# A change to a kernel

A Trainium2 kernel in raw Bass for eight cores. Each change is traced through the code before it is run; then its result is given, and at the end why.

## The inputs

From the reference program:

~~~python
kernel_name = 'mk_seq_postln_d1_jaxref_2048_bd54ba'
def setup_inputs(seed: int = 0):
    np.random.seed(seed)
    _w = jnp.asarray
    def _L0_attn_setup():
        import jax, jax.numpy as jnp
        import numpy as np
        B, T, D = (4, 2048, 2048)
        HS, NH, NG = (128, 16, 4)
        R = NH // NG
        key = jax.random.key(seed)
        ks = jax.random.split(key, 8)
        s = 0.02
        return {'x': jax.random.normal(ks[0], (B, T, D), dtype=jnp.float32), 'WQ': jax.random.normal(ks[1], (HS * NH, D), dtype=jnp.float32) * s, 'bQ': jax.random.normal(ks[2], (HS * NH,), dtype=jnp.float32) * s, 'WK': jax.random.normal(ks[3], (HS * NG, D), dtype=jnp.float32) * s, 'bK': jax.random.normal(ks[4], (HS * NG,), dtype=jnp.float32) * s, 'WV': jax.random.normal(ks[5], (HS * NG, D), dtype=jnp.float32) * s, 'bV': jax.random.normal(ks[6], (HS * NG,), dtype=jnp.float32) * s, 'proj': jax.random.normal(ks[7], (HS * NH, D), dtype=jnp.float32) * s}
    _L0_attn_in = _L0_attn_setup()
    def _L0_ffn_setup():
        import jax, jax.numpy as jnp
        import numpy as np
        HIDDEN = 2048
        INTER = 5632
        B, S = (2, 2048)
        def _ternary(key, shape):
            return jax.random.randint(key, shape, -1, 2).astype(jnp.float32)
        key = jax.random.key(seed)
        ks = jax.random.split(key, 7)
        x = jax.random.normal(ks[0], (B, S, HIDDEN), dtype=jnp.float32)
        gate_w = _ternary(ks[1], (INTER, HIDDEN))
        up_w = _ternary(ks[2], (INTER, HIDDEN))
        down_w = _ternary(ks[3], (HIDDEN, INTER))
        gate_s = jax.random.uniform(ks[4], (INTER,), minval=0.01, maxval=0.1, dtype=jnp.float32)
        up_s = jax.random.uniform(ks[5], (INTER,), minval=0.01, maxval=0.1, dtype=jnp.float32)
        down_s = jax.random.uniform(ks[6], (HIDDEN,), minval=0.01, maxval=0.1, dtype=jnp.float32)
        return {'x': x, 'gate_w': gate_w, 'up_w': up_w, 'down_w': down_w, 'gate_s': gate_s, 'up_s': up_s, 'down_s': down_s}
    _L0_ffn_in = _L0_ffn_setup()
    _d = {
        "L0_attn_x": _L0_attn_in["x"],
        "L0_attn_WQ": _L0_attn_in["WQ"],
        "L0_attn_bQ": _L0_attn_in["bQ"],
        "L0_attn_WK": _L0_attn_in["WK"],
        "L0_attn_bK": _L0_attn_in["bK"],
        "L0_attn_WV": _L0_attn_in["WV"],
        "L0_attn_bV": _L0_attn_in["bV"],
        "L0_attn_proj": _L0_attn_in["proj"],
        "L0_ffn_gate_w": _L0_ffn_in["gate_w"],
        "L0_ffn_up_w": _L0_ffn_in["up_w"],
        "L0_ffn_down_w": _L0_ffn_in["down_w"],
        "L0_ffn_gate_s": _L0_ffn_in["gate_s"],
        "L0_ffn_up_s": _L0_ffn_in["up_s"],
        "L0_ffn_down_s": _L0_ffn_in["down_s"],
    }
    _x0 = _d["L0_attn_x"]
    _d["L0_attn_x"] = jax.random.normal(jax.random.fold_in(jax.random.key(seed), 1), (2, 4096, 2048), dtype=_x0.dtype)
    del _x0
    return _d
~~~

## The kernel

This version passes the check below. Parts that the changes do not touch are left out, as marked.

~~~python
import math
import numpy as np
import ml_dtypes
import concourse.bass as bass
import concourse.mybir as mybir
from concourse.bass_utils import run_bass_kernel_spmd
F32 = mybir.dt.float32
BF16 = mybir.dt.bfloat16
AF = mybir.ActivationFunctionType
OP = mybir.AluOpType
AX = mybir.AxisListType
D = 2048
CT = 16
DQ = 512
T = 4096
NQ = 1024
NT = 8
IT = 44
HI = 6
# ... lines 20 to 24 left out
class Prog:
# ... lines 26 to 36 left out
    def op(self, eng, fn, waits=(), inc=True):
        name = self.sem(self.own[eng]) if inc else None
        self.q[eng].append((fn, [w for w in waits if w is not None], name, 1))
# ... lines 40 to 43 left out
    def pe(self, fn, waits=(), inc=False):
        return self.op("tensor", fn, waits, inc)
    def ve(self, fn, waits=(), inc=True):
        return self.op("vector", fn, waits, inc)
    def se(self, fn, waits=(), inc=True):
        return self.op("scalar", fn, waits, inc)
    def dma(self, eng, fn, sem, waits=()):
        name = self.sem(sem)
        self.q[eng].append((fn, [w for w in waits if w is not None], name, 16))
        self.cnt[name] += 16
        return (name, self.cnt[name])
    def wait(self, eng, waits):
        self.q[eng].append((None, [w for w in waits if w is not None], None, 0))
    def emit(self):
        with self.nc.Block() as blk:
            for eng, items in self.q.items():
                def body(e, items=items):
                    seen = {}
                    for fn, waits, name, k in items:
                        for s, v in waits:
# ... lines 64 to 73 left out
def build_program():
# ... lines 75 to 77 left out
    xT = din("xT", [NT, 128, CT, 512])
# ... lines 79 to 81 left out
    wvd = din("wvd", [128, CT, DQ])
# ... lines 83 to 90 left out
    gsd = din("gsd", [128, IT])
    usd = din("usd", [128, IT])
    dsd = din("dsd", [1, D])
    mskd = din("mskd", [128, 512], BF16)
    idbd = din("idbd", [128, 128], BF16)
    outd = nc.dram_tensor("outd", [NQ, D], F32, kind="ExternalOutput").ap()
    x1fd = nc.dram_tensor("x1fd", [NQ, D], F32, kind="Internal").ap()
    out_r = outd.rearrange("(q p) o -> q p o", p=128)
    x1f_r = x1fd.rearrange("(q p) o -> q p o", p=128)
    x1f_c = x1fd.rearrange("(q p) o -> p q o", p=128)
    def sb(name, shape, dt, kb):
        return nc.alloc_sbuf_tensor_at(name, [128] + shape, dt, offset=BASE + int(kb * KB))
    kT = [sb("kT%d" % j, [4, 512], BF16, 80 + 8 * j) for j in range(HI)]
    vv = [sb("vv%d" % j, [4, 512], BF16, kb) for j, kb in enumerate((84, 92, 100, 108, 116, 124, 16, 20))]
    wkn = sb("wkn", [4, D], BF16, 0)
    qw = sb("qw", [CT, 256], BF16, 24)
    wk = sb("wk", [CT, DQ], BF16, 0)
    wv = sb("wv", [CT, DQ], BF16, 64)
# ... lines 109 to 115 stand in the diff
    qn = sb("qn", [DQ], BF16, 205)
    LSC = sb("lsc", [4, 512], F32, 24)
    LPP = [sb("lpp0", [4, 512], BF16, 184), sb("lpp1", [3, 512], BF16, 188)]
    LZN = sb("lzn", [512], BF16, 191)
    USC = sb("usc_", [8, 512], F32, 152)
    UPP = sb("upp", [8, 512], BF16, 184)
    UZN = sb("uzn", [512], BF16, 78)
    x1b = sb("x1b", [D], BF16, 74)
    y1 = [sb("y1%d" % i, [D], F32, kb) for i, kb in enumerate((168, 176, 152, 160))]
    pt = [sb("pt%d" % i, [4, 128], BF16, 192 + i) for i in range(4)]
    zT = [sb("zT%d" % i, [4, 128], BF16, 196 + i) for i in range(4)]
    x1T = [sb("x1T0", [CT, 512], BF16, 0), sb("x1T1", [CT, 512], BF16, 16)]
    gu = [sb("gu%d" % i, [2, CT, 128], BF16, 32 + 8 * i) for i in range(4)]
    hT = [sb("hT0", [IT, 512], BF16, 64), sb("hT1", [IT, 512], BF16, 108)]
    dT = [sb("dT%d" % i, [4, 512], BF16, 152 + 4 * i) for i in range(8)]
# ... lines 131 to 136 stand in the diff
    msk = sb("msk", [512], BF16, 204)
    o = 206.0
    def small(name, shape, dt=F32, size=4):
        nonlocal o
        t = sb(name, shape, dt, o)
        o += -(-math.prod(shape) * size // 32) * 32 / KB
        return t
    gsc = small("gsc", [IT])
    usc = small("usc", [IT])
    bkc = small("bkc", [4])
    bkh = small("bkh", [4, 2], BF16, 2)
# ... lines 148 to 151 left out
    mx = small("mx", [2, 8])
    nmx = small("nmx", [NT])
    sm = small("sm", [NT, 2])
    rec = small("rec", [NT])
    st = small("st", [2, 4, 6])
    mv = small("mv", [2, 2])
# ... lines 158 to 164 stand in the diff
    bank = [nc.alloc_psum_tensor("pb%d" % i, [128, 512], F32) for i in range(8)]
    bankb = [b[:].bitcast(BF16) for b in bank]
    P = Prog(nc)
    bf = [None] * 8
    t_wk, t_wv = [None] * CT, [None] * CT
    t_x = [[None] * CT for _ in range(NT)]
    def load_piece(dst, src, lo, hi, sem, table, waits=()):
        tk = P.dma("gpsimd", lambda e: e.dma_start(out=dst[:, lo:hi, :], in_=src[:, lo:hi, :]),
                   sem, waits)
        for ct in range(lo, hi):
# ... lines 175 to 188 stand in the diff
    const("bkc", bkc[:], bkd)
    const("bvb", bvb[:], bvr.broadcast_to([128, DQ]), [t_x[0][4]])
    const("bqr", stg[0][:], bqr.unsqueeze(0).broadcast_to([128, 4, DQ]), [t_x[1][15]])
    for nm, dst, src in (("bq16", bq16[:], bqd), ("idb", idb[:], idbd), ("msk", msk[:], mskd),
                         ("gsc", gsc[:], gsd), ("usc", usc[:], usd)):
        const(nm, dst, src)
# ... lines 195 to 198 left out
    def stage(src, table, i, dst, b, gate=None):
        tl = P.dma("sync", lambda e: e.dma_start(out=stg[b][:], in_=src), "stg%d" % b,
                   [t_stg[b], gate])
        fold_q.append((b, tl, table, i, dst))
    def fold():
        b, tl, table, i, dst = fold_q.pop(0)
        t1 = P.ve(lambda e: e.tensor_add(stg[b][:, 0:2, :], stg[b][:, 0:2, :], stg[b][:, 2:4, :]),
                  [tl])
        t_stg[b] = table[i] = P.ve(
# ... lines 208 to 210 left out
    def stage_wq(b, gate=None):
        nonlocal n_wq
        i = n_wq
        n_wq += 1
        stage(wqd[i], t_wq, i, wqs[:, i, :], b, gate)
# ... lines 216 to 221 left out
    def folds_wq(n):
        for _ in range(n):
            b = fold()
            if n_wq < CT:
                stage_wq(b)
            else:
                stage_pj(b)
    def folds_pj(n):
        for _ in range(n):
            b = fold()
            if n_pj < 16 and b < 2:
                stage_pj(b)
    t_kT = [[None] * 4 for _ in range(NT)]
    t_vv = [None] * 32
    t_own = [None] * 6
    t_qT = [None] * NT
    t_kv = [None] * NT
    def evac_k(j, dq, bk, tm):
        t_kT[j][dq] = bf[bk] = P.se(lambda e: e.activation(
            out=kT[j][:, dq, :], in_=bank[bk][:], func=AF.Identity,
            bias=bkc[:, dq:dq + 1]), [tm, t_c["bkc"]])
    def evac_v(j, sv, bk, tm):
        t_vv[j * 4 + sv] = bf[bk] = P.ve(lambda e: e.tensor_add(
# ... lines 245 to 255 stand in the diff
            tm = mm_k(j, dq, ct, bk, [t_x[j][ct], bf[bk] if ct == 0 else None], ct == CT - 1)
        evac_k(j, dq, bk, tm)
    def v_group(j, sv, bk):
        for ct in range(CT):
# ... lines 260 to 290 stand in the diff
                tm = P.pe(lambda e, ct=ct, dq=dq: e.matmul(
                    bank[dq][:], wqs[:, ct, dq * 128:(dq + 1) * 128], xown[:, ct, :],
                    start=(ct == 0), stop=(ct == CT - 1)),
                    [t_wq[ct], t_own[3], bf[dq]] if ct == 0 else [t_wq[ct]], ct == CT - 1)
                if ct == CT - 1:
                    t_qT[0] = bf[dq] = P.se(lambda e, dq=dq: e.activation(
                        out=qT[:, dq, 0:512], in_=bank[dq][:], func=AF.Identity,
                        bias=bqc[:, dq:dq + 1]), [tm, t_bqc])
        for i in range(1, 4):
            t_qT[i] = t_qT[0]
    t_qn = [None] * NT
# ... lines 302 to 308 stand in the diff
                start=(ct == 0), stop=(ct == CT - 1)),
                [bf[bk], t_wq[CT - 1], t_own[5]] if ct == 0 else (), ct == CT - 1)
        if i > 5:
            t_kv[i] = tm
        t_qn[i] = bf[bk] = P.ve(lambda e: e.tensor_add(qn[:], bank[bk][:], bqb[:]),
                                [tm, t_bqb, t_qn_free])
    def q_turn(i, bk):
        nonlocal t_qn_free
        for dq in range(4):
            tm = P.pe(lambda e, dq=dq: e.transpose(
                bankb[bk][:, dq * 128:(dq + 1) * 128], qn[:, dq * 128:(dq + 1) * 128],
                idb[:]), [bf[bk], t_qn[i], t_c["idb"]] if dq == 0 else (), dq == 3)
        t_qn_free = tm
# ... lines 322 to 343 stand in the diff
            t_bqc = P.ve(lambda e: e.tensor_reduce(bqc[:], bq16[:], axis=AX.X, op=OP.add),
                         [t_c["bq16"]])
            t_bqb = t_stg[0] = P.ve(
                lambda e: e.tensor_add(bqb[:], stg[0][:, 0, :], stg[0][:, 1, :]), [t])
            stage_wq(0)
        if j < 5:
            folds_wq([0, 3, 4, 4, 5][j])
        if j == 5:
            load_x(6, [t_kv[4], t_own[4], t_wq[14]])
            load_x(7, [t_kv[5], t_own[5]])
            t_wkn = [P.dma("gpsimd", lambda e, h=h: e.dma_start(
# ... lines 355 to 359 left out
    place = {i: m for m, i in enumerate(order)}
# ... lines 361 to 364 left out
    t_zn_free = None
    t_pt = [None] * 4
    t_zT = [None] * 4
    t_zTr = [None] * NT
    t_exp = [None] * NT
# ... lines 370 to 380 stand in the diff
                    bank[6][:, 2 * (i - HI):2 * (i - HI) + 2], qT[:, g, i * 128:(i + 1) * 128],
                    bkh[:, g, :], start=(g == 0), stop=(g == 3)),
                    [bf[6], t_bkh, t_qT[6], t_qT[7]] if i == 6 and g == 0 else (), i == 7 and g == 3)
        t_qb = bf[6] = P.ve(lambda e: e.tensor_reduce(
            qb[:], bank[6][:, 0:4].rearrange("p (i h) -> p i h", i=2), axis=AX.X, op=OP.add), [tm])
        for h in range(8):
            bk = (0, 1, 7)[h % 3]
            for d in (2 * h, 2 * h + 1):
                for g in range(4):
                    tm = P.pe(lambda e, d=d, g=g, bk=bk: e.matmul(
                        bank[bk][:, (d % 2) * 256:(d % 2 + 1) * 256],
                        wkn[:, g, d * 128:(d + 1) * 128], qT[:, g, HI * 128:NQ],
                        start=(g == 0), stop=(g == 3)),
                        [bf[bk], *t_wkn, t_qT[6], t_qT[7]] if d % 2 == 0 and g == 0 else (),
                        d % 2 == 1 and g == 3)
            dst = qw[:, 2 * h:2 * h + 2, :].rearrange("p d t -> p (d t)")
            if h % 2 == 0:
                t_a = bf[bk] = P.se(lambda e, dst=dst, bk=bk: e.activation(
                    out=dst, in_=bank[bk][:], func=AF.Copy), [tm, t_sc["l"]])
            else:
                t_b = bf[bk] = P.ve(lambda e, dst=dst, bk=bk: e.tensor_copy(dst, bank[bk][:]),
                                    [tm, t_sc["l"]])
        t_qw = t_a
        t_qw2.append(t_b)
    t_z = [None] * NT
    t_zn = [None] * NT
    t_x1b = [None] * NT
    t_xb_free = None
    t_st1 = [None] * NT
# ... lines 410 to 415 stand in the diff
    def sc_of(i):
        return (USC, "u") if i > 3 else (LSC, "l")
    def pp_of(i):
        return (UPP, "u") if i > 3 else (LPP[(3 - i) % 2], (3 - i) % 2)
    buf1 = [0, 1, 0, 1, 0, 1, 2, 3]
    def load_xq(m):
        i, b = order[m], buf1[m]
        w = [t_st1[order[m - 2]], t_x1b[order[m - 2]]] if 2 <= m < 6 else ([t_stg[b]] if m < 2 else [t_exp[4][-1]])
        t_xq[i] = P.dma("sync", lambda e: e.dma_start(out=y1[b][:], in_=xq[i]), "xq%d" % b,
                        [t for t in w if t is not None])
    def scores(i):
# ... lines 427 to 433 stand in the diff
                for dq in range(4):
                    tm = P.pe(lambda e, c=c, dq=dq, bk=bk: e.matmul(
                        bank[bk][:], qT[:, dq, i * 128:(i + 1) * 128], kT[c][:, dq, :],
                        start=(dq == 0), stop=(dq == 3 and c < i)),
                        [bf[bk], t_qT[i], t_kT[c][3]] if dq == 0 else (), dq == 3 and c < i)
# ... lines 439 to 445 stand in the diff
                tm = P.pe(lambda e, bk=bk: e.matmul(
                    bank[bk][:], idb[:], msk[:], start=False, stop=True), [t_c["msk"], t_c["idb"]], True)
            tv = bf[bk] = P.ve(lambda e, c=c, bk=bk: e.tensor_scalar(
                out=buf[:, i - c, :], in0=bank[bk][:],
                scalar1=qb[:, i - HI:i - HI + 1] if c >= HI else 0.0, scalar2=None,
                op0=OP.add, op1=OP.max, accum_out=mx[:, b, c:c + 1]),
                [tm, t_sc.get(key), t_qb if c >= HI else None])
        tn = P.ve(lambda e: e.tensor_reduce(
            nmx[:, i:i + 1], mx[:, b, 0:i + 1], axis=AX.X, op=OP.max, negate=True), [tv])
        t_nm[i] = tn
        t_last_sc[i] = tm
    def softmax(i):
        buf, key = sc_of(i)
        pb, pkey = pp_of(i)
        tn = t_nm[i]
        n = i + 1
        cuts = [(0, (n + 1) // 2, 0), ((n + 1) // 2, n, 1)] if n > 2 else [(0, n, 0)]
        te = []
        for lo, hi, h in cuts:
            te.append(P.se(lambda e, lo=lo, hi=hi, h=h: e.activation(
                out=pb[:, lo:hi, :], in_=buf[:, lo:hi, :], func=AF.Exp,
                bias=nmx[:, i:i + 1], scale=1.0, accum_out=sm[:, i, h:h + 1]), [tn, t_pp.get(pkey)]))
        t_sc[key] = te[-1]
        t_exp[i] = [te[0] if p < cuts[0][1] else te[-1] for p in range(n)]
    def turn_p(i, c):
        nonlocal nt, npt
        pb, pkey = pp_of(i)
        bk = T_BANKS[nt % len(T_BANKS)]
        nt += 1
        r = npt % 4
        npt += 1
        for j in range(4):
            tm = P.pe(lambda e, j=j: e.transpose(
                bankb[bk][:, j * 128:(j + 1) * 128], pb[:, i - c, j * 128:(j + 1) * 128], idb[:]),
                [bf[bk], t_exp[i][i - c]] if j == 0 else (), j == 3)
        t_pp[pkey] = tm
        tv = bf[bk] = P.se(lambda e: e.activation(
# ... lines 483 to 494 stand in the diff
                r, tv = ready[m - 2]
                for j in range(4):
                    first, last = m == 2 and j == 0, m == len(cs) + 1 and j == 3
                    tm = P.pe(lambda e, c=c, r=r, j=j, first=first, last=last: e.matmul(
                        bank[Z_BANK][:], pt[r][:, j, :], vv[c][:, j, :],
                        start=first, stop=last),
                        [tv, t_vv[c * 4 + 3], bf[Z_BANK] if first else None] if j == 0 else (), j == 3)
                t_pt[r] = tm
            if m in hooks:
                hooks[m]()
        t_z[i] = tm
        zn = UZN if i > 3 else LZN
        t_zn[i] = bf[Z_BANK] = P.ve(lambda e: e.tensor_copy(zn[:], bank[Z_BANK][:]),
                                    [tm, t_zn_free])
# ... lines 509 to 511 left out
        bk = T_BANKS[nt % len(T_BANKS)]
# ... lines 513 to 520 left out
    def reciprocal(i):
        if i > 1:
            t1 = P.ve(lambda e: e.tensor_scalar(
                out=rec[:, i:i + 1], in0=sm[:, i, 0:1], scalar1=sm[:, i, 1:2], scalar2=RSQ,
                op0=OP.add, op1=OP.mult), [t_exp[i][-1]])
        else:
            t1 = P.ve(lambda e: e.tensor_scalar(
                out=rec[:, i:i + 1], in0=sm[:, i, 0:1], scalar1=RSQ, scalar2=None,
                op0=OP.mult), [t_exp[i][-1]])
        t_rec[i] = P.ve(lambda e: e.reciprocal(rec[:, i:i + 1], rec[:, i:i + 1]), [t1])
    def project(i, c, pb):
        b, h = buf1[place[i]], place[i] % 2
        if c == 0:
            reciprocal(i)
        for d in range(4):
            tm = P.pe(lambda e, d=d: e.matmul(
                bank[pb][:], zT[i % 4][:, d, :], pjs[:, d, c * 512:(c + 1) * 512],
                start=(d == 0), stop=(d == 3)),
                [bf[pb], t_zTr[i], t_pj[4 * c + 3]] if d == 0 else (), d == 3)
        ty = bf[pb] = P.ve(lambda e: e.scalar_tensor_tensor(
# ... lines 541 to 550 stand in the diff
                out=ve_[:, h:h + 1], in0=mv[:, h, 1:2], scalar1=float(EPS), scalar2=None, op0=OP.add),
                [t1])
    def norm_a(i):
        b, h = buf1[place[i]], place[i] % 2
        t1 = P.se(lambda e: e.activation(out=lnv[:, h:h + 1], in_=ve_[:, h:h + 1], func=AF.Ln), [t_stat[i]])
        t1 = P.se(lambda e: e.activation(out=rstd[:, h:h + 1], in_=lnv[:, h:h + 1], func=AF.Exp,
                                         scale=-0.5), [t1])
        t_n[i] = P.ve(lambda e: e.tensor_scalar(
            out=y1[b][:], in0=y1[b][:], scalar1=mv[:, h, 0:1], scalar2=rstd[:, h:h + 1],
            op0=OP.subtract, op1=OP.mult), [t1])
        t_st1[i] = P.dma("sync", lambda e: e.dma_start(out=x1f_r[i], in_=y1[b][:]), "x1f%d" % b, [t_n[i]])
    def norm_b(i):
        m, b = place[i], buf1[place[i]]
        t_x1b[i] = P.se(lambda e: e.activation(out=x1b[:], in_=y1[b][:], func=AF.Copy),
                        [t_n[i], t_xb_free])
        if m + 2 < 6:
            load_xq(m + 2)
    def turn_x1(i):
        nonlocal nt, t_xb_free
        for h in range(2):
            bk = T_BANKS[nt % len(T_BANKS)]
            nt += 1
            for d in range(8):
                tm = P.pe(lambda e, d=d, h=h, bk=bk: e.transpose(
                    bankb[bk][:, d * 128:(d + 1) * 128],
                    x1b[:, (h * 8 + d) * 128:(h * 8 + d + 1) * 128], idb[:]),
                    [bf[bk], t_x1b[i]] if d == 0 else (), d == 7)
            src = bankb[bk].rearrange("p (d t) -> p d t", d=8)
            dst = x1T[i // 4][:, h * 8:h * 8 + 8, (i % 4) * 128:(i % 4 + 1) * 128]
            if h == 0:
                ta = bf[bk] = P.se(lambda e, dst=dst, src=src: e.activation(
                    out=dst, in_=src, func=AF.Copy), [tm])
            else:
                tb = bf[bk] = P.ve(lambda e, dst=dst, src=src: e.tensor_copy(dst, src), [tm])
        t_xb_free = tm
        t_x1T[i] = [ta, tb]
# ... lines 587 to 591 left out
    t_h = [[None, None] for _ in range(IT)]
    nu = 0
    def load_gu(it, waits=()):
        nonlocal ngu
        s = ngu % 4
        ngu += 1
        gu_at[it] = (s, P.dma("gpsimd", lambda e: e.dma_start(out=gu[s][:], in_=gud[it]),
                              "gu%d" % s, list(waits) + [t_gu_free[s]]))
    def half(it, tch, w, bk, more=()):
        s, tg = gu_at[it]
        xw = [t for i in range(4 * tch, 4 * tch + 4) for t in t_x1T[i]]
        for ct in range(CT):
            tm = P.pe(lambda e, ct=ct: e.matmul(
                bank[bk][:], gu[s][:, w, ct, :], x1T[tch][:, ct, :],
                start=(ct == 0), stop=(ct == CT - 1)),
                [tg, bf[bk]] + xw if ct == 0 else (), ct == CT - 1)
        t_gu_free[s] = tm
        return tm
    def unit(it, tch, gb, ub, more=(), between=()):
        nonlocal nu
        s = nu % 2
        nu += 1
        tm = half(it, tch, 0, gb)
        ta = bf[gb] = P.se(lambda e: e.activation(
            out=sil[s][:], in_=bank[gb][:], func=AF.Silu, scale=gsc[:, it:it + 1]),
            [tm, t_sil[s], t_c["gsc"], *more])
        for fn in between:
            fn()
        tm = half(it, tch, 1, ub)
# ... lines 621 to 634 stand in the diff
    scores(2)
    softmax(2)
    folds_pj(1)
    q_turn(4, 5)
# ... lines 639 to 644 stand in the diff
    scores(1)
    softmax(1)
    folds_pj(1)
# ... lines 648 to 653 stand in the diff
    values(1)
    q_tile(7, 1)
    folds_pj(1)
    scores(0)
    softmax(0)
    folds_pj(1)
    turn_z(1)
# ... lines 661 to 666 stand in the diff
    v_group(7, 3, 0)
    turn_z(0)
    query_keys()
    folds_pj(2)
    load_xq(0)
    load_xq(1)
    FIRST = 6
    u_more = [t_vv[31], t_qn[7]]
    def part(i, c, pb):
        return lambda: project(i, c, pb)
    prev = None
    for i, lo in ((7, 3), (6, 2), (5, 1), (4, 0)):
        scores(i)
        if i == 6:
            for it in range(4):
                load_gu(it, [t_last_sc[6]] if it == 0 else ())
        if prev is not None:
            turn_x1(lo + 1)
        softmax(i)
        if prev is not None:
            turn_z(prev)
# ... lines 688 to 694 stand in the diff
    load_xq(7)
    T_BANKS.remove(7)
    project(7, 0, 0)
    project(7, 1, 1)
# ... lines 699 to 721 stand in the diff
    att_end = [w for i in range(NT) for w in t_x1T[i]] + [t_st1[i] for i in (7, 6, 5, 4)]
    ring = [0, 1, 2, 3, 4, 5, 6, 7]
    nr = 0
    seq = [(2, 1), (3, 1), (4, 1), (5, 1)]
    again = [0, 1]
    for it in range(FIRST, IT):
        seq += [(it, 1), (it, 0)]
        if it in (12, 20):
            seq.append(((it - 12) // 8, 1))
    loads = [s[0] for n, s in enumerate(seq) if n >= 4 and s[1] == 1]
    t_dT = [None] * 44
    t_dT_free = [None] * 44
    def load_dT(s, waits):
        t_dT[s] = P.dma("gpsimd", lambda e: e.dma_start(out=dT[s % 8][:], in_=dnd[s // 11, s % 11]),
                        "dT%d" % (s % 8), waits)
    left = {}
    for it, h in seq:
        left[it] = left.get(it, 0) + 1
    for n, (it, h) in enumerate(seq):
        unit(it, h, ring[nr % 8], ring[(nr + 1) % 8], att_end if n == 0 else ())
        nr += 2
        left[it] -= 1
        if left[it] == 0 and loads:
            load_gu(loads.pop(0))
        if (it, h) == (16, 0):
            for s in range(8):
                load_dT(s, att_end)
    t_ds = [None] * 4
    t_add = [None] * NT
    t_x1r = None
    t_out = []
    gate_end = [t_h[IT - 1][0], t_h[IT - 1][1]]
    def down(ch):
        nonlocal t_x1r
        t_ds[ch] = P.dma("sync", lambda e, ch=ch: e.dma_start(
            out=dsb[ch % 2][:], in_=dsd[:, ch * 512:(ch + 1) * 512].broadcast_to([128, 512])),
            "ds%d" % (ch % 2), [t_add[NT - 1]] if ch >= 2 else gate_end)
# ... lines 759 to 769 stand in the diff
            s = ch * 11 + it // 4
            for tt in range(NT):
                hw = t_h[IT - 5] if it == 0 else (t_h[IT - 1] if it == IT - 4 else [])
                tm = mm(tt, it, [t_dT[s], bf[tt] if it == 0 else None, *hw], it % 4 == 3 and tt == NT - 1)
            if it % 4 == 3:
                t_dT_free[s] = tm
                if s + 8 < 44:
# ... lines 777 to 797 stand in the diff
                t1 = P.se(lambda e, tt=tt: e.activation(
# ... lines 799 to 814 stand in the diff
            if s + 8 < 44:
                load_dT(s + 8, [tm])
        if ch < 3:
            for tt in range(NT):
                t_add[tt] = P.ve(lambda e, tt=tt: e.tensor_add(
                    y2[:, tt, ch * 512:(ch + 1) * 512], y2[:, tt, ch * 512:(ch + 1) * 512],
                    x1r[:, tt, :]), [t_st[tt], t_x1r])
                P.ve(lambda e, tt=tt: e.bn_stats(
# ... lines 823 to 829 stand in the diff
    b, cc = c // 4, c % 4
    return b, (np.arange(NT)[:, None] * 512 + cc * 128 + np.arange(128)[None, :]).reshape(-1)
def kernel(L0_attn_x, L0_attn_WQ, L0_attn_bQ, L0_attn_WK, L0_attn_bK,
           L0_attn_WV, L0_attn_bV, L0_attn_proj, L0_ffn_gate_w, L0_ffn_up_w,
           L0_ffn_down_w, L0_ffn_gate_s, L0_ffn_up_s, L0_ffn_down_s):
# ... lines 835 to 842 left out
    wvd = con(WV.reshape(DQ, CT, 128).transpose(2, 1, 0))
    wknd = con(WK.reshape(4, 128, D).transpose(1, 0, 2))
    wqd = con(WQ.reshape(4, DQ, CT, 128).transpose(2, 3, 0, 1))
    prd = con(proj.reshape(4, 4, 128, 4, 512).transpose(1, 3, 2, 0, 4))
    g4 = arr(L0_ffn_gate_w).reshape(IT, 128, CT, 128).transpose(0, 3, 2, 1)
    u4 = arr(L0_ffn_up_w).reshape(IT, 128, CT, 128).transpose(0, 3, 2, 1)
# ... lines 849 to 871 left out
        in_maps.append(dict(shared, xT=xTc, xq=con(x[b][own].reshape(NT, 128, D)), mskd=con(m)))
# ... lines 873 to 879 left out
~~~

## The check

Each version is built for the chip and then run in the instruction-level simulator with its race detector on. The run must end, and the outputs must be finite and agree with the reference within bounds. A version can fail by a data race, a semaphore race, a deadlock, NaN or inf, wrong values, a read of memory that it has not written, or a refusal by the build. The simulator fills memory that was never written with NaN and refuses most reads of bytes that still belong to an earlier tile.

## Change 1, to the kernel above

~~~diff
--- before.py
+++ after.py
@@ -109,7 +109,8 @@
     wqs = sb("wqs", [CT, DQ], BF16, 152)
     xown = sb("xown", [CT, 512], BF16, 16)
     xown4 = [sb("xown4", [CT, 128], BF16, 192), sb("xown5", [CT, 128], BF16, 196)]
-    xch = [sb("xch0", [CT, 512], BF16, 32), sb("xch1", [CT, 512], BF16, 48)]
+    xch = [sb("xch%d" % i, [CT, 512], BF16, kb) for i, kb in enumerate((32, 48, 128))]
+    XB = [0, 1, 2, 1, 0, 1, 0, 1]
     stg = [sb("stg%d" % i, [4, 512], F32, 168 + 8 * i) for i in range(3)]
     pjs = sb("pjs", [4, D], BF16, 128)
     qT = sb("qT", [4, NQ], BF16, 144)
@@ -131,6 +132,7 @@
     sil = [sb("sil%d" % i, [512], F32, 200 + 2 * i) for i in range(2)]
     y2 = sb("y2", [NT, D], F32, 0)
     x1r = sb("x1r", [NT, 512], F32, 184)
+    x1n = sb("x1n", [128], F32, 205.5)
     dsb = [sb("dsb0", [512], F32, 200), sb("dsb1", [512], F32, 202)]
     bvb = sb("bvb", [DQ], F32, 200)
     bqb = sb("bqb", [DQ], F32, 202)
@@ -158,7 +160,7 @@
     ve_ = small("vpe", [2])
     lnv = small("lnv", [2])
     rstd = small("rstd", [2])
-    st2 = sb("st2", [NT, 4, 6], F32, 204)
+    st2 = sb("st2", [NT, 5, 6], F32, 204)
     mv2 = sb("mv2", [NT, 2], F32, 205)
     lv2 = sb("lv2", [NT, 3], F32, 205.25)
     assert o <= 207.8
@@ -175,14 +177,16 @@
             table[ct] = tk
     def load_x(j, waits):
         for p in range(4):
-            load_piece(xch[j % 2], xT[j], 4 * p, 4 * p + 4, "x%d_%d" % (j % 2, p), t_x[j],
+            load_piece(xch[XB[j]], xT[j], 4 * p, 4 * p + 4, "x%d_%d" % (XB[j], p), t_x[j],
                        waits if p == 0 else ())
     cuts0 = [0, 2, 4, 8, 12, 14, 16]
     for p, (lo, hi) in enumerate(zip(cuts0, cuts0[1:])):
         load_piece(wk, wkd, lo, hi, "wk%d" % p, t_wk)
         load_piece(xch[0], xT[0], lo, hi, "xa%d" % p, t_x[0])
-        load_piece(wv, wvd, lo, hi, "wv%d" % p, t_wv)
-    load_x(1, [t_wk[14]])
+    load_x(1, [t_wk[8]])
+    for p in range(4):
+        load_piece(wv, wvd, 4 * p, 4 * p + 4, "wv%d" % p, t_wv, [t_x[0][15]])
+    load_x(2, [t_wv[7]])
     t_c = {}
     def const(nm, dst, src, waits=()):
         t_c[nm] = P.dma("sync", lambda e: e.dma_start(out=dst, in_=src), "c_" + nm, waits)
@@ -245,11 +249,11 @@
             vv[j][:, sv, :], bank[bk][:], bvb[:]), [tm, t_c["bvb"]])
     def mm_k(j, dq, ct, bk, waits, inc):
         return P.pe(lambda e: e.matmul(
-            bank[bk][:], wk[:, ct, dq * 128:(dq + 1) * 128], xch[j % 2][:, ct, :],
+            bank[bk][:], wk[:, ct, dq * 128:(dq + 1) * 128], xch[XB[j]][:, ct, :],
             start=(ct == 0), stop=(ct == CT - 1)), waits, inc)
     def mm_v(j, sv, ct, bk, waits, inc):
         return P.pe(lambda e: e.matmul(
-            bank[bk][:], xch[j % 2][:, ct, sv * 128:(sv + 1) * 128], wv[:, ct, :],
+            bank[bk][:], xch[XB[j]][:, ct, sv * 128:(sv + 1) * 128], wv[:, ct, :],
             start=(ct == 0), stop=(ct == CT - 1)), waits, inc)
     def k_group(j, dq, bk):
         for ct in range(CT):
@@ -260,31 +264,27 @@
             tm = mm_v(j, sv, ct, bk, [t_wv[ct], t_x[j][ct], bf[bk] if ct == 0 else None], ct == CT - 1)
         evac_v(j, sv, bk, tm)
         t_kv[j] = tm
-    def k_outer(j):
-        for lo in range(0, CT, 4):
-            for dq in range(4):
-                for ct in range(lo, lo + 4):
-                    tm = mm_k(j, dq, ct, dq, [t_x[j][ct], bf[dq] if ct == 0 else None], ct == CT - 1)
-                if lo + 4 == CT:
-                    evac_k(j, dq, dq, tm)
     def own_copy(j):
         dst = xown[:, :, j * 128:(j + 1) * 128] if j < 4 else xown4[j - 4][:]
-        t_own[j] = P.ve(lambda e: e.tensor_copy(dst, xch[j % 2][:, :, 0:128]),
+        t_own[j] = P.ve(lambda e: e.tensor_copy(dst, xch[XB[j]][:, :, 0:128]),
                         [t_x[j][ct] for ct in range(CT)])
-    def kv_first():
-        for lo, hi in zip(cuts0, cuts0[1:]):
+    def k_outer(j, cuts, b0):
+        for lo, hi in zip(cuts, cuts[1:]):
             for dq in range(4):
                 for ct in range(lo, hi):
-                    tm = mm_k(0, dq, ct, dq, [t_wk[ct], t_x[0][ct]], ct == CT - 1)
+                    tm = mm_k(j, dq, ct, b0 + dq, [t_wk[ct], t_x[j][ct]], ct == CT - 1)
                 if hi == CT:
-                    evac_k(0, dq, dq, tm)
+                    evac_k(j, dq, b0 + dq, tm)
+    def v_outer(j, b0):
+        for lo in range(0, CT, 4):
             for sv in range(4):
-                for ct in range(lo, hi):
-                    tm = mm_v(0, sv, ct, 4 + sv, [t_wv[ct]], ct == CT - 1)
-                if hi == CT:
-                    evac_v(0, sv, 4 + sv, tm)
-        t_kv[0] = tm
-        own_copy(0)
+                for ct in range(lo, lo + 4):
+                    tm = mm_v(j, sv, ct, b0 + sv, [t_wv[ct], bf[b0 + sv] if ct == 0 else None],
+                              ct == CT - 1)
+                if lo + 4 == CT:
+                    evac_v(j, sv, b0 + sv, tm)
+        t_kv[j] = tm
+        own_copy(j)
     def q_batch():
         for ct in range(CT):
             for dq in range(4):
@@ -302,7 +302,7 @@
     t_qn_free = None
     t_bqb = None
     def q_tile(i, bk):
-        src = xown4[i - 4][:] if i < 6 else xch[i % 2][:, :, 0:128]
+        src = xown4[i - 4][:] if i < 6 else xch[XB[i]][:, :, 0:128]
         for ct in range(CT):
             tm = P.pe(lambda e, ct=ct: e.matmul(
                 bank[bk][:], src[:, ct, :], wqs[:, ct, :],
@@ -322,22 +322,26 @@
         t_qT[i] = bf[bk] = P.se(lambda e: e.activation(
             out=qT[:, :, i * 128:(i + 1) * 128],
             in_=bankb[bk][:, 0:512].rearrange("p (d t) -> p d t", d=4), func=AF.Copy), [tm])
-    kv_first()
-    stage_wq(1, t_x[1][15])
+    k_outer(0, cuts0, 0)
+    k_outer(1, [0, 4, 8, 12, 16], 4)
+    v_outer(0, 0)
+    stage_wq(1, t_wv[15])
     stage_wq(2)
     t_wkn = None
     for j in range(1, HI):
-        if j < 5:
-            load_x(j + 1, [t_kv[j - 1], t_own[j - 1]])
-        if j == 1:
-            k_outer(j)
-        else:
+        if 1 < j < 5:
+            u = (None, None, 1, 0, 3)[j]
+            load_x(j + 1, [t_kv[u], t_own[u]])
+        if j > 1:
             for dq in range(4):
                 k_group(j, dq, dq)
         tk = t_kT[j][3]
-        for sv in range(4):
-            v_group(j, sv, 4 + sv)
-        own_copy(j)
+        if j == 1:
+            v_outer(1, 4)
+        else:
+            for sv in range(4):
+                v_group(j, sv, 4 + sv)
+            own_copy(j)
         if j == 1:
             t = P.ve(lambda e: e.tensor_add(stg[0][:, 0:2, :], stg[0][:, 0:2, :], stg[0][:, 2:4, :]),
                      [t_c["bqr"]])
@@ -370,11 +374,11 @@
     t_nm = [None] * NT
     t_last_sc = [None] * NT
     t_qw = t_qb = None
+    t1 = P.ve(lambda e: e.tensor_copy(bkh[:, :, 0], bkc[:]), [t_c["bkc"]])
+    t_bkh = P.ve(lambda e: e.tensor_sub(bkh[:, :, 1], bkc[:], bkh[:, :, 0]), [t1])
     t_qw2 = []
     def query_keys():
         nonlocal t_qw, t_qb
-        t1 = P.ve(lambda e: e.tensor_copy(bkh[:, :, 0], bkc[:]), [t_c["bkc"]])
-        t_bkh = P.ve(lambda e: e.tensor_sub(bkh[:, :, 1], bkc[:], bkh[:, :, 0]), [t1])
         for i in (6, 7):
             for g in range(4):
                 tm = P.pe(lambda e, i=i, g=g: e.matmul(
@@ -410,6 +414,7 @@
     t_xq = [None] * NT
     t_x1T = [None] * NT
     t_stat = [None] * NT
+    t_y = [[None] * 4 for _ in range(NT)]
     t_rec = [None] * NT
     t_norm = [None] * NT
     t_n = [None] * NT
@@ -427,7 +432,7 @@
         nonlocal ns
         b = place[i] % 2
         buf, key = sc_of(i)
-        for c in range(i, -1, -1):
+        for c in [c for c in range(i, -1, -1) if c < HI] + [c for c in range(i, -1, -1) if c >= HI]:
             bk = S_BANKS[ns % 2]
             ns += 1
             if c < HI:
@@ -439,7 +444,7 @@
             else:
                 for ct in range(CT):
                     tm = P.pe(lambda e, c=c, ct=ct, bk=bk: e.matmul(
-                        bank[bk][:], qw[:, ct, (i - HI) * 128:(i - HI + 1) * 128], xch[c % 2][:, ct, :],
+                        bank[bk][:], qw[:, ct, (i - HI) * 128:(i - HI + 1) * 128], xch[XB[c]][:, ct, :],
                         start=(ct == 0), stop=(ct == CT - 1 and c < i)),
                         [bf[bk], t_qw, *t_qw2, t_x[c][15]] if ct == 0 else (), ct == CT - 1 and c < i)
             if c == i:
@@ -483,12 +488,15 @@
             out=pt[r][:].rearrange("p j t -> p (j t)"), in_=bankb[bk][:, 0:512], func=AF.Copy),
             [tm, t_pt[r]])
         return r, tv
+    turned = {}
+    def turn_ahead(i):
+        turned[i] = [turn_p(i, c) for c in range(i, max(i - 3, -1), -1)]
     def values(i, hooks=None):
         hooks = hooks or {}
         cs = list(range(i, -1, -1))
-        ready = {}
+        ready = dict(enumerate(turned.get(i, [])))
         for m in range(len(cs) + 2):
-            if m < len(cs):
+            if m < len(cs) and m not in ready:
                 ready[m] = turn_p(i, cs[m])
             if m >= 2:
                 c = cs[m - 2]
@@ -541,10 +549,14 @@
             out=y1[b][:, c * 512:(c + 1) * 512], in0=bank[pb][:], scalar=rec[:, i:i + 1],
             in1=y1[b][:, c * 512:(c + 1) * 512], op0=OP.mult, op1=OP.add),
             [tm, t_rec[i], t_xq[i]])
-        ts = P.ve(lambda e: e.bn_stats(out=st[:, h, c, :], in_=y1[b][:, c * 512:(c + 1) * 512]),
-                  [ty])
         t_zT[i % 4] = tm
-        if c == 3:
+        t_y[i][c] = ty
+    def stats(i, cols):
+        b, h = buf1[place[i]], place[i] % 2
+        for c in cols:
+            ts = P.ve(lambda e, c=c: e.bn_stats(out=st[:, h, c, :], in_=y1[b][:, c * 512:(c + 1) * 512]),
+                      [t_y[i][c]])
+        if cols[-1] == 3:
             t1 = P.ve(lambda e: e.bn_aggr(out=mv[:, h, :], in_=st[:, h].rearrange("p a s -> p (a s)")),
                       [ts])
             t_stat[i] = P.ve(lambda e: e.tensor_scalar(
@@ -621,14 +633,15 @@
         t_h[it][tch] = bf[ub] = t_sil[s] = P.ve(lambda e: e.scalar_tensor_tensor(
             out=hT[tch][:, it, :], in0=bank[ub][:], scalar=usc[:, it:it + 1],
             in1=sil[s][:], op0=OP.mult, op1=OP.mult), [tm, ta, t_c["usc"], *more])
+    folds_pj(1)
     v_group(6, 0, 0)
     q_turn(5, 5)
-    folds_pj(1)
     scores(3)
     softmax(3)
     folds_pj(1)
     q_tile(4, 1)
     folds_pj(1)
+    turn_ahead(3)
     v_group(6, 1, 0)
     folds_pj(1)
     values(3)
@@ -639,6 +652,7 @@
     v_group(6, 2, 1)
     folds_pj(1)
     turn_z(3)
+    turn_ahead(2)
     v_group(6, 3, 0)
     folds_pj(1)
     values(2)
@@ -648,6 +662,7 @@
     q_tile(6, 1)
     folds_pj(1)
     turn_z(2)
+    turn_ahead(1)
     v_group(7, 0, 0)
     folds_pj(1)
     q_turn(6, 5)
@@ -661,6 +676,7 @@
     v_group(7, 1, 0)
     folds_pj(1)
     q_turn(7, 5)
+    turn_ahead(0)
     v_group(7, 2, 1)
     folds_pj(1)
     values(0)
@@ -688,7 +704,8 @@
         project(lo, 0, 0)
         project(lo, 1, 1)
         project(lo, 2, 0)
-        values(i, {1: part(lo, 3, 1), i - 1: lambda lo=lo: norm_a(lo),
+        stats(lo, (0, 1, 2))
+        values(i, {1: lambda lo=lo: (project(lo, 3, 1), stats(lo, (3,))), i - 1: lambda lo=lo: norm_a(lo),
                    i + 1: lambda lo=lo: norm_b(lo)})
         prev = i
     load_xq(6)
@@ -699,23 +716,20 @@
     turn_x1(0)
     project(7, 2, 7)
     project(7, 3, 6)
+    stats(7, (0, 1, 2, 3))
     turn_z(4)
     unit(0, 0, 0, 1, u_more, [lambda: norm_a(7)])
     norm_b(7)
     load_gu(4)
-    project(6, 0, 7)
-    project(6, 1, 6)
-    unit(1, 0, 0, 1, u_more, [part(6, 2, 7), part(6, 3, 6), lambda: turn_x1(7), lambda: norm_a(6)])
-    norm_b(6)
-    load_gu(5)
-    project(5, 0, 7)
-    project(5, 1, 6)
-    unit(2, 0, 0, 1, u_more, [part(5, 2, 7), part(5, 3, 6), lambda: turn_x1(6), lambda: norm_a(5)])
-    norm_b(5)
-    project(4, 0, 7)
-    project(4, 1, 6)
-    unit(3, 0, 0, 1, u_more, [part(4, 2, 7), part(4, 3, 6), lambda: turn_x1(5), lambda: norm_a(4)])
-    norm_b(4)
+    for n, i in ((1, 6), (2, 5), (3, 4)):
+        project(i, 0, 7)
+        project(i, 1, 6)
+        unit(n, 0, 0, 1, u_more, [lambda: stats(i, (0, 1)), part(i, 2, 7), part(i, 3, 6),
+                                  lambda: stats(i, (2, 3)), lambda: turn_x1(i + 1),
+                                  lambda: norm_a(i)])
+        norm_b(i)
+        if n == 1:
+            load_gu(5)
     unit(4, 0, 0, 1, u_more)
     turn_x1(4)
     unit(5, 0, 0, 1, u_more)
@@ -759,11 +773,11 @@
         t_x1r = P.dma("sync", lambda e, ch=ch: e.dma_start(
             out=x1r[:], in_=x1f_c[:, :, ch * 512:(ch + 1) * 512]), "x1r",
             [t_st1[i] for i in range(NT)] + (gate_end if ch == 0 else [t_add[NT - 1]]))
-        def mm(tt, it, waits, inc):
+        def mm(tt, it, waits, inc, lo=0, hi=512, bk=None):
             s = ch * 11 + it // 4
             return P.pe(lambda e: e.matmul(
-                bank[tt][:], hT[tt // 4][:, it, (tt % 4) * 128:(tt % 4 + 1) * 128], dT[s % 8][:, it % 4, :],
-                start=(it == 0), stop=(it == IT - 1)), waits, inc)
+                bank[tt if bk is None else bk][:, 0:hi - lo], hT[tt // 4][:, it, (tt % 4) * 128:(tt % 4 + 1) * 128], dT[s % 8][:, it % 4, lo:hi],
+                start=(it == (cut if lo else 0)), stop=(it == IT - 1)), waits, inc)
         cut = 40 if ch < 3 else 16
         tm = None
         for it in range(cut):
@@ -777,21 +791,31 @@
                     load_dT(s + 8, [tm])
         t_st = [None] * NT
         for tt in range(NT):
-            for it in range(cut, IT):
-                s = ch * 11 + it // 4
-                hw = t_h[IT - 1] if it == IT - 4 else []
-                tm = mm(tt, it, [t_dT[s], *hw] if it % 4 == 0 else (), it == IT - 1)
-            t_st[tt] = bf[tt] = P.ve(lambda e, tt=tt: e.scalar_tensor_tensor(
-                out=y2[:, tt, ch * 512:(ch + 1) * 512], in0=bank[tt][:], scalar=1.0,
-                in1=dsb[ch % 2][:], op0=OP.mult, op1=OP.mult), [tm, t_ds[ch], *(gate_end if ch == 0 else ())])
+            narrow = ch == 3 and tt == NT - 1
+            for lo, hi, bk in [(0, 384, tt), (384, 512, 0)] if narrow else [(0, 512, tt)]:
+                for it in range(cut, IT):
+                    s = ch * 11 + it // 4
+                    hw = t_h[IT - 1] if it == IT - 4 else []
+                    ws = [t_dT[s], *hw] if it % 4 == 0 else []
+                    tm = mm(tt, it, ws + [bf[0]] if lo and it == cut else ws, it == IT - 1, lo, hi, bk)
+                c0, c1 = ch * 512 + lo, ch * 512 + hi
+                e0, e1 = (0, 512) if narrow and not lo else (lo, hi)
+                dst = x1n if lo else y2[:, tt, :]
+                t_st[tt] = P.ve(lambda e, tt=tt, lo=lo, hi=hi, bk=bk, dst=dst, e0=e0, e1=e1: e.scalar_tensor_tensor(
+                    out=dst[:, 0:128] if lo else dst[:, ch * 512 + e0:ch * 512 + e1],
+                    in0=bank[bk][:, e0 - lo:e1 - lo], scalar=1.0,
+                    in1=dsb[ch % 2][:, e0:e1], op0=OP.mult, op1=OP.mult),
+                    [tm, t_ds[ch], *(gate_end if ch == 0 else ())])
+                if ch == 3:
+                    ta = P.ve(lambda e, tt=tt, lo=lo, e0=e0, e1=e1, dst=dst: e.tensor_add(
+                        y2[:, tt, ch * 512 + e0:ch * 512 + e1], y2[:, tt, ch * 512 + e0:ch * 512 + e1],
+                        dst[:, 0:128] if lo else x1r[:, tt, e0:e1]), [t_st[tt], t_x1r])
+                    tb = P.ve(lambda e, tt=tt, lo=lo, c0=c0, c1=c1: e.bn_stats(
+                        out=st2[:, tt, 4 if lo else ch, :], in_=y2[:, tt, c0:c1]), [ta])
+            bf[tt] = t_st[tt]
             if ch == 3:
-                ta = P.ve(lambda e, tt=tt: e.tensor_add(
-                    y2[:, tt, ch * 512:(ch + 1) * 512], y2[:, tt, ch * 512:(ch + 1) * 512],
-                    x1r[:, tt, :]), [t_st[tt], t_x1r])
-                tb = P.ve(lambda e, tt=tt: e.bn_stats(
-                    out=st2[:, tt, ch, :], in_=y2[:, tt, ch * 512:(ch + 1) * 512]), [ta])
-                t1 = P.ve(lambda e, tt=tt: e.bn_aggr(
-                    out=mv2[:, tt, :], in_=st2[:, tt].rearrange("p a s -> p (a s)")), [tb])
+                t1 = P.ve(lambda e, tt=tt, n=5 if narrow else 4: e.bn_aggr(
+                    out=mv2[:, tt, :], in_=st2[:, tt, 0:n, :].rearrange("p a s -> p (a s)")), [tb])
                 t1 = P.ve(lambda e, tt=tt: e.tensor_scalar(
                     out=lv2[:, tt, 0:1], in0=mv2[:, tt, 1:2], scalar1=float(EPS), scalar2=None,
                     op0=OP.add), [t1])
@@ -799,16 +823,28 @@
                     out=lv2[:, tt, 1:2], in_=lv2[:, tt, 0:1], func=AF.Ln), [t1])
                 t1 = P.se(lambda e, tt=tt: e.activation(
                     out=lv2[:, tt, 2:3], in_=lv2[:, tt, 1:2], func=AF.Exp, scale=-0.5), [t1])
-                npart = 4 if tt == NT - 1 else 1
-                w = D // npart
-                for q in range(npart):
-                    tn = P.ve(lambda e, tt=tt, q=q, w=w: e.tensor_scalar(
-                        out=y2[:, tt, q * w:(q + 1) * w], in0=y2[:, tt, q * w:(q + 1) * w],
-                        scalar1=mv2[:, tt, 0:1], scalar2=lv2[:, tt, 2:3],
-                        op0=OP.subtract, op1=OP.mult), [t1])
-                    t_out.append(P.dma("sync", lambda e, tt=tt, q=q, w=w: e.dma_start(
-                        out=out_r[tt][:, q * w:(q + 1) * w], in_=y2[:, tt, q * w:(q + 1) * w]),
-                        "out", [tn]))
+                if tt < NT - 1:
+                    pieces = [(0, D, "vector")]
+                else:
+                    pieces = [(1280, 1664, "scalar"), (0, 640, "vector"), (1664, D, "scalar"),
+                              (640, 1280, "vector")]
+                    tb = P.ve(lambda e, tt=tt: e.tensor_scalar(
+                        out=lv2[:, tt, 0:1], in0=mv2[:, tt, 0:1], scalar1=lv2[:, tt, 2:3],
+                        scalar2=-1.0, op0=OP.mult, op1=OP.mult), [t1])
+                for c0, c1, eng in pieces:
+                    if eng == "vector":
+                        tn = P.ve(lambda e, tt=tt, c0=c0, c1=c1: e.tensor_scalar(
+                            out=y2[:, tt, c0:c1], in0=y2[:, tt, c0:c1],
+                            scalar1=mv2[:, tt, 0:1], scalar2=lv2[:, tt, 2:3],
+                            op0=OP.subtract, op1=OP.mult), [t1])
+                    else:
+                        tn = P.se(lambda e, tt=tt, c0=c0, c1=c1: e.activation(
+                            out=y2[:, tt, c0:c1], in_=y2[:, tt, c0:c1], func=AF.Identity,
+                            scale=lv2[:, tt, 2:3], bias=lv2[:, tt, 0:1]), [tb])
+                    t_out.append(P.dma("sync" if eng == "vector" else "scalar",
+                                       lambda e, tt=tt, c0=c0, c1=c1: e.dma_start(
+                                           out=out_r[tt][:, c0:c1], in_=y2[:, tt, c0:c1]),
+                                       "out" if eng == "vector" else "outs", [tn]))
         s0 = ch * 11 + cut // 4
         for s in range(s0, ch * 11 + 11):
             t_dT_free[s] = tm
@@ -823,7 +859,7 @@
                     out=st2[:, tt, ch, :], in_=y2[:, tt, ch * 512:(ch + 1) * 512]), [t_add[tt]])
     for ch in range(4):
         down(ch)
-    P.wait("sync", [t_out[-1]])
+    P.wait("sync", [t_out[-1], t_out[-2]])
     P.emit()
     return nc
 def rows(c):
~~~

### Trace

1. Hunks in order.
- `xch` gains buffer 2 at 128–144 KB; `XB` maps chunks to buffers.
- `x1n` [128] F32 at 205.5 KB; `st2` grows to [8,5,6].
- Loads: `wv` in four pieces after x1; `load_x(2)` early; semaphores `x2_p`.
- `mm_k`, `mm_v`, `own_copy`, `q_tile`, `scores` index by `XB`.
- `kv_first` replaced by `k_outer(j, cuts, b0)` and `v_outer`; new load gates `u`.
- `bkh` writes hoisted out of `query_keys`.
- `scores` chunk order changed.
- `turn_ahead` added; `pt` slots, T banks.
- `bn_stats` moved into `stats`; one `folds_pj(1)` moved earlier.
- `down`: tile 7 of ch 3 split, second part in bank 0 through `x1n`; final norm in four pieces; semaphore `outs`; final wait.

2. Space. `xch2` is 16×512×2 = 16384 B, 128 to 144 KB, exactly `pjs`, ending where `qT` starts; `vv5` at 124 ends at 128. `st2` is 8×5×6×4 = 960 B from 204 KB, below `mv2` at 205. `lv2` is 96 B from 205.25. `x1n` is 512 B, 205.5 to 206.0, ending where `small` starts. It overlaps `qn` (205–206), last read in `q_turn(7, 5)`; step 10 orders that.

3. Can a `pjs` write hit chunk 2 while it is read? Readers: PE in `k_group(2)`, `v_group(2)`, VectorE in `own_copy(2)`. `folds_wq` counts 3, 4, 4, 5 give 16 folds; three stagings precede them, so `n_wq` reaches 16 at fold 13 and folds 14–16 (j = 4) call `stage_pj`. The first pj fold is the moved `folds_pj(1)`, after `evac_v(2, 3)`, which waits on the last chunk-2 matmul, and `own_copy(2)` on the VectorE queue, with dozens of semaphore-waited VectorE ops between. The fold's write line and `stage_pj` are left out. The move passes over `v_group(6, 0, 0)` and `q_turn(5, 5)`, neither touching `stg` or `pjs`.

4. Buffer reuse. j=2: `load_x(3)` into buffer 1, waits `t_kv[1]`, `t_own[1]`, set by `v_outer(1, 4)`. j=3: `load_x(4)` into buffer 0, u=0. j=4: `load_x(5)` into buffer 1, u=3, the last holder. Chunk 6 (buffer 0) waits on chunk 4, chunk 7 (buffer 1) on chunk 5. Every gate names the previous tenant. Semaphore `x1_p` counts 16, 32, 48, 64, each load issued after its predecessor was consumed.

5. Start-up banks. `k_outer(0)` banks 0–3, `k_outer(1)` banks 4–7, both first users, so no `bf` wait is needed. `v_outer(0, 0)` and `v_outer(1, 4)` wait `bf[b0 + sv]`, the ScalarE evacuations. They carry no `t_x` wait, but all pieces of each chunk were waited on by earlier PE matmuls in `k_outer`. `k_group(2, dq, dq)` waits `bf[dq]` from `evac_v(0)`. The `wv` load waits `t_x[0][15]`, already issued on the same queue: no cycle forms.

6. `bkh`: the copy waits `t_c["bkc"]`, the subtraction waits `t1`; `query_keys` reads `t_bkh` as an enclosing name and its first matmul waits on it.

7. `scores(7)` order: 5,4,3,2,1,0,7,6; `scores(6)`: 5…0,6. `tv` remains the last evacuation, the mask matmul still follows chunk c == i. `t_last_sc[6]` gates `load_gu(0)` into 32 KB onward (`xch0`, `xch1`); it is now the mask matmul after the chunk-6 matmuls, and the Trainium skill, TensorE: Matmul & The Clock Gate, states that matmuls end in program order. That gate covers the last `xch` reads.

8. `turn_ahead(3)` turns c = 3,2,1 into three slots; `values(3)` turns c = 0 at m=3 into the fourth. `turn_ahead(2)` gives c = 2,1,0, (1) gives 1,0, (0) gives 0. At most four are live; each copy into a slot used before waits `t_pt[r]`, set in `values` by the last matmul that read that slot. Each call follows its `softmax`. Does an interleaved group clash with a T bank? `T_BANKS` is left out; transposes wait `bf[bk]`, and so do `v_group` and `q_turn`.

9. `stats`: each `bn_stats` waits `t_y[i][c]`; `bn_aggr` waits the last. The lambdas close over `i` but run inside `unit` in the same trip. `t_stat[i]` is set before `norm_a(i)` in all three call sites. `st[:, h]` reuse is two tiles apart, behind the `bn_aggr`, `t_stat`, Ln, Exp chain.

10. Narrow tile, ch=3, tt=7, cut=16. its 0–15 fill bank 7 over 512 columns with `start` at it 0. Part one adds its 16–43 into columns 0:384 with `start` false. The evacuation uses e0,e1 = 0,512: `y2[7, 1536:2048]` = bank × `dsb`, plus `x1r`; columns 384:512 hold the partial of its 0–15 plus the residual. Part two: bank 0 columns 0:128, `start` at it 16, first matmul waits `bf[0]`, the tt=0 evacuation of this chunk. The Trainium skill, PSUM — Partial Sum Buffer, says a first matmul clears bits of its own bank only, so bank 7 is untouched, and PE in bank 0 beside VectorE in bank 7 does not collide. `x1n` = bank 0 × `dsb[384:512]`, waiting `tm`, far behind the PE read of `qn`; `ta` waits on it and adds into `y2[7, 1920:2048]`. The earlier write there is two VectorE ops back, and the `bn_stats` between waited on it. Scale distributes over the split, the residual is added once.

11. Closures: `ch` is fixed per call; tt, lo, hi, bk, dst, c0, c1 are bound as defaults or `mm` arguments. Is the variance right with pieces of 512, 512, 512, 384, 128? `bn_aggr` reads five records, slots 0–3 and 4 all written (c0:c1 = 1536:1920, 1920:2048). How it weights unequal counts, the Trainium skill does not say; nothing printed shows a fault. Tiles 0–6 read `0:4` only, contiguous.

12. Final pieces. `tb` overwrites `lv2[7, 0]` after Exp, which followed Ln's read. ScalarE computes x·rstd − mean·rstd, waiting `tb`; SBUF pointer scale and bias are legal. Pieces 0:640, 640:1280, 1280:1664, 1664:2048 are disjoint and cover D. The DMAs wait `tn`. `out` counts 7+2 DMAs = 144, `outs` 32; `t_out[-1]` is (`out`, 144), `t_out[-2]` is (`outs`, 32), both full totals, so no partial sum meets them. The number of semaphores rises by about three.

13. Weighing. No printed line yields a certain fault. The riskiest new access is bank 0 reused for tile 7, closed by `ws + [bf[0]] if lo and it == cut`; next comes `xch2` over `pjs`, closed through `evac_v(2, 3)` and the semaphore-waited VectorE ops between. Possible but unshown: unequal weighting in `bn_aggr`, or a same-engine overwrite flagged at `pjs`. The forecast is a pass.

Verdict before the run: it passes the check (chance of passing: 70 in 100).

### Result

The version passed the check. It also gave the right result on a Trainium2 chip.

## Why change 1 passed

A near version failed with a data race:

~~~text
PsumBankConflict: PSUM bank conflict (core 0): DVE READ(pb7) and the earlier PE WRITE(pb7) both use PSUM bank 7, partitions 0-31, and nothing orders them: the earlier instruction is PE instruction #6117 and engine DVE is only synchronized with PE instructions through #6100.
Prior Instruction I-7693 :  PE Matmult out=[dt.float32@pb7_set+384:[[512, 128], [1, 128]]] in=[dt.bfloat16@dT1_103_set+384:[[2048, 128], [1, 128]], dt.bfloat16@hT1_101_set+16768:[[22528, 128], [1, 128]]] start_tensor_calc=False stop_tensor_calc=False tile_size=(128, 128) tile_position=(0, 0) 
[cut]
~~~

From that version to this one:

~~~diff
--- before.py
+++ after.py
@@ -133,4 +133,5 @@
     y2 = sb("y2", [NT, D], F32, 0)
     x1r = sb("x1r", [NT, 512], F32, 184)
+    x1n = sb("x1n", [128], F32, 205.5)
     dsb = [sb("dsb0", [512], F32, 200), sb("dsb1", [512], F32, 202)]
     bvb = sb("bvb", [DQ], F32, 200)
@@ -773,9 +774,9 @@
             out=x1r[:], in_=x1f_c[:, :, ch * 512:(ch + 1) * 512]), "x1r",
             [t_st1[i] for i in range(NT)] + (gate_end if ch == 0 else [t_add[NT - 1]]))
-        def mm(tt, it, waits, inc, lo=0, hi=512):
+        def mm(tt, it, waits, inc, lo=0, hi=512, bk=None):
             s = ch * 11 + it // 4
             return P.pe(lambda e: e.matmul(
-                bank[tt][:, lo:hi], hT[tt // 4][:, it, (tt % 4) * 128:(tt % 4 + 1) * 128], dT[s % 8][:, it % 4, lo:hi],
-                start=(it == 0), stop=(it == IT - 1 and hi == 512)), waits, inc)
+                bank[tt if bk is None else bk][:, 0:hi - lo], hT[tt // 4][:, it, (tt % 4) * 128:(tt % 4 + 1) * 128], dT[s % 8][:, it % 4, lo:hi],
+                start=(it == (cut if lo else 0)), stop=(it == IT - 1)), waits, inc)
         cut = 40 if ch < 3 else 16
         tm = None
@@ -791,23 +792,28 @@
         t_st = [None] * NT
         for tt in range(NT):
-            parts = [(0, 384), (384, 512)] if ch == 3 and tt == NT - 1 else [(0, 512)]
-            for lo, hi in parts:
+            narrow = ch == 3 and tt == NT - 1
+            for lo, hi, bk in [(0, 384, tt), (384, 512, 0)] if narrow else [(0, 512, tt)]:
                 for it in range(cut, IT):
                     s = ch * 11 + it // 4
                     hw = t_h[IT - 1] if it == IT - 4 else []
-                    tm = mm(tt, it, [t_dT[s], *hw] if it % 4 == 0 else (), it == IT - 1, lo, hi)
+                    ws = [t_dT[s], *hw] if it % 4 == 0 else []
+                    tm = mm(tt, it, ws + [bf[0]] if lo and it == cut else ws, it == IT - 1, lo, hi, bk)
                 c0, c1 = ch * 512 + lo, ch * 512 + hi
-                t_st[tt] = P.ve(lambda e, tt=tt, lo=lo, hi=hi, c0=c0, c1=c1: e.scalar_tensor_tensor(
-                    out=y2[:, tt, c0:c1], in0=bank[tt][:, lo:hi], scalar=1.0,
-                    in1=dsb[ch % 2][:, lo:hi], op0=OP.mult, op1=OP.mult),
+                e0, e1 = (0, 512) if narrow and not lo else (lo, hi)
+                dst = x1n if lo else y2[:, tt, :]
+                t_st[tt] = P.ve(lambda e, tt=tt, lo=lo, hi=hi, bk=bk, dst=dst, e0=e0, e1=e1: e.scalar_tensor_tensor(
+                    out=dst[:, 0:128] if lo else dst[:, ch * 512 + e0:ch * 512 + e1],
+                    in0=bank[bk][:, e0 - lo:e1 - lo], scalar=1.0,
+                    in1=dsb[ch % 2][:, e0:e1], op0=OP.mult, op1=OP.mult),
                     [tm, t_ds[ch], *(gate_end if ch == 0 else ())])
                 if ch == 3:
-                    ta = P.ve(lambda e, tt=tt, lo=lo, hi=hi, c0=c0, c1=c1: e.tensor_add(
-                        y2[:, tt, c0:c1], y2[:, tt, c0:c1], x1r[:, tt, lo:hi]), [t_st[tt], t_x1r])
+                    ta = P.ve(lambda e, tt=tt, lo=lo, e0=e0, e1=e1, dst=dst: e.tensor_add(
+                        y2[:, tt, ch * 512 + e0:ch * 512 + e1], y2[:, tt, ch * 512 + e0:ch * 512 + e1],
+                        dst[:, 0:128] if lo else x1r[:, tt, e0:e1]), [t_st[tt], t_x1r])
                     tb = P.ve(lambda e, tt=tt, lo=lo, c0=c0, c1=c1: e.bn_stats(
                         out=st2[:, tt, 4 if lo else ch, :], in_=y2[:, tt, c0:c1]), [ta])
             bf[tt] = t_st[tt]
             if ch == 3:
-                t1 = P.ve(lambda e, tt=tt, n=3 + len(parts): e.bn_aggr(
+                t1 = P.ve(lambda e, tt=tt, n=5 if narrow else 4: e.bn_aggr(
                     out=mv2[:, tt, :], in_=st2[:, tt, 0:n, :].rearrange("p a s -> p (a s)")), [tb])
                 t1 = P.ve(lambda e, tt=tt: e.tensor_scalar(
~~~

The tightest place is the split of tile 7 at ch = 3. The Trainium skill, PSUM — Partial Sum Buffer, states that two engines in one bank × quadrant collide even on disjoint columns; the message enforces that rule.

The near version wrote both parts into `bank[tt][:, lo:hi]`. I-7693 writes `pb7_set+384`, 128 columns: part two. `hT1` offset 16768 = 32×512 + 384 gives it = 32, the 17th matmul of its 16–43, which matches #6117 against #6100. The DVE read is not printed; it is part one's evacuation, which waits on PE only through part one's `tm` (#6100), since part two's evacuation waits on a matmul later than #6117. That version on a chip: not run.

Here `(384, 512, 0)` sends part two to bank 0, so part one's `tm` is the last write to bank 7 and its reader waits on it. `ws + [bf[0]] if lo and it == cut` keeps PE out of bank 0 until tile 0's evacuation ends. `start=(it == (cut if lo else 0))` opens a fresh sum. `e0, e1 = (0, 512)` carries the its 0–15 partial and the residual into `y2`, and `x1n` adds the rest once. Before the change, the evacuation waited on the bank's final matmul.

The trace in hindsight. The forecast was right. Step 10 decided it: PE in bank 0 beside VectorE in bank 7, with the `bf[0]` wait.

Step 10 has one false count: "two VectorE ops back". The earlier `tensor_add` is three back, with `bn_stats` and the `x1n` evacuation between; the ordering stands.

Step 3 rested on left-out lines (`stage_pj`, the fold's write line, whether the moved fold is the first `pjs` fold), and step 8 on the unprinted `T_BANKS`. The detector flagged neither place. Step 11 left the weighting of `bn_aggr` over 384 and 128 columns open; the correct chip result shows only that any effect stays within bounds for these inputs.

To carry over. When one matmul output is split by columns so that the first part is evacuated while PE still writes the later part, check that the later part writes another PSUM bank, that its first matmul waits on that bank's last reader and sets `start`, and that any partial sum left in the first bank is added exactly once.
